# A change to a kernel

A Trainium2 kernel in raw Bass. Each change is traced through the code before it is run; then its result is given, and at the end why.

## The inputs

From the reference program:

~~~python
kernel_name = 'mk_vit_tower_postln_d1_tok_img1024_r4_734a75'
~~~

The reference program's inputs, by name, type and shape:

~~~text
x: float32 [32, 3, 96, 96]
L0_tok_W: float32 [256, 768]
L0_tok_b: float32 [256]
L0_tok_cls_token: float32 [1, 1, 256]
L0_tok_pos_embedding: float32 [1, 37, 256]
L0_attn_Wp: float32 [256, 40]
L0_attn_bp: float32 [40]
L0_attn_Wv: float32 [256, 256]
L0_attn_Wo: float32 [256, 256]
L0_ffn_ln_gamma: float32 [256]
L0_ffn_ln_beta: float32 [256]
L0_ffn_fc1_q: int32 [256, 1024]
L0_ffn_fc1_scales: float32 [2, 1024]
L0_ffn_fc1_bias: float32 [1024]
L0_ffn_fc2_q: int32 [1024, 256]
L0_ffn_fc2_scales: float32 [8, 256]
L0_ffn_fc2_bias: float32 [256]
~~~

## The kernel

This version passes the check below.

~~~python
from contextlib import ExitStack
import concourse.bass as bass
from concourse import mybir
ALU = mybir.AluOpType
ACT = mybir.ActivationFunctionType
F32 = mybir.dt.float32
BF16 = mybir.dt.bfloat16
I32 = mybir.dt.int32
EPS = 1e-5
MASKED = -16384.0
ZERO_POINT = 128.0
def vit_block(nc, x, tok_W, tok_b, cls_token, pos, Wp, bp, Wv, Wo, ln_gamma, ln_beta,
              fc1_q, fc1_scales, fc1_bias, fc2_q, fc2_scales, fc2_bias, out):
    B, C, IMG, _ = x.shape
    D, PATCH_DIM = tok_W.shape
    T = pos.shape[1]
    NP = T - 1
    PATCH = 16
    GRID = IMG // PATCH
    KT = PATCH_DIM // 128
    E2 = D // 128
    HALF = B // 2
    HR = HALF * GRID
    HD = Wp.shape[1]
    H = 8
    DEPTH = HD // H
    DH = D // H
    HQ = 128 // 32
    HG = H // HQ
    NTOK = B * T
    IT = 3
    R = IT * T
    TILES = -(-B // IT)
    CI = 8
    CHUNKS = B // CI
    CP = CI * NP
    F = fc1_q.shape[1]
    FB = F // 128
    FQ = FB // 2
    G1, G2 = fc1_scales.shape[0], fc2_scales.shape[0]
    PARTS = 3
    HALF_PATCH = PATCH * IMG // 2
    KEEP_BUSY = {"before the weights": 10, "before the first half": 2, "before the second half": 3}
    FIRST = NTOK % 128
    OUTS = 1 + NTOK // 128
    PAIR = 2 * 128
    OUT_AT = {1: 0, 2: 1, 3: 2, 4: 3, 5: 4, 7: 5, 8: 6, 9: 7, 10: 8}
    TURN_AT = {2: 0, 3: 1, 4: 2, 5: 3, 6: 4, 8: 5, 9: 6, 10: 7, 11: 8}
    HIDDEN_AT = {3: 0, 5: 1, 8: 2, 10: 3}
    SECOND_HALF_AT = {5: 1, 8: 3, 10: 5}
    BOTH_HALVES_AT = {4: 0, 6: 2, 9: 4, 11: 6}
    FIRST_HALF_AT = {4: 1, 7: 3, 9: 5}
    LAST = 11
    NA, NB = 4, 8
    SIGNS = NA + NB
    FIRST_SIGN = 2
    def images(t):
        return min(IT, B - t * IT)
    def rows(t):
        return images(t) * T
    def there(t):
        return 0 <= t < TILES
    def width(b):
        return 128 if b else FIRST
    def first_token(b):
        return FIRST + 128 * (b - 1) if b else 0
    def tokens_of(b):
        return slice(first_token(b), first_token(b) + width(b))
    def in_pair(b):
        at = width(b - 1) if b % 2 else 0
        return slice(at, at + width(b))
    def pair_width(p):
        return width(2 * p) + width(2 * p + 1)
    with ExitStack() as ctx:
        def sb(name, shape, dt=F32):
            return ctx.enter_context(nc.sbuf_tensor(name, shape, dt))
        def ps(name, shape):
            return ctx.enter_context(nc.psum_tensor(name, shape, F32))
        def sem(name):
            return ctx.enter_context(nc.semaphore(name))
        bank_s = ps("bank_s", [128, 4, 512])
        bank_p = ps("bank_p", [128, 512])
        bank_w = ps("bank_w", [128, 512])
        bank_o = ps("bank_o", [128, 512])
        bank_z = ps("bank_z", [128, 512])
        vec_bank = bank_s[:, 1, 3 * HR:512]
        ident = sb("ident", [128, 128])
        allowed = sb("allowed", [128, IT, T])
        ones_keys = sb("ones_keys", [128, DH])
        weight_row = sb("weight_row", [1, HQ, NA, NB])
        weight_col = sb("weight_col", [128, 1])
        var_scale = sb("var_scale", [128, 3])
        var_shift = sb("var_shift", [128, 3])
        exponents = sb("exponents", [128, 3])
        quarter_eps = sb("quarter_eps", [128, 1])
        half_power = sb("half_power", [128, 1])
        x_rows = sb("x_rows", [HR, 2 * C, PATCH * IMG])
        x_pat = sb("x_pat", [HR, 2, GRID, PATCH * PATCH])
        xT = sb("xT", [128, KT, 2, GRID, HR])
        w_rows = sb("w_rows", [128, E2, PATCH_DIM])
        wT = sb("wT", [128, KT, D])
        pos_rows = sb("pos_rows", [T, D])
        N_VEC = 4 * E2 + FB
        vec_rows = sb("vec_rows", [N_VEC, 128])
        vec_cols = sb("vec_cols", [128, N_VEC])
        tokb_col, cls_col, gamma_col, beta_col = (vec_cols[:, i * E2:(i + 1) * E2] for i in range(4))
        b1_col = vec_cols[:, 4 * E2:N_VEC]
        posb = sb("posb", [128, E2, T])
        hT = sb("hT", [128, E2, NTOK])
        wvp = sb("wvp", [128, E2, D + HD])
        signs = sb("signs", [128, H, SIGNS])
        phi = sb("phi", [128, H, NA * NB])
        phi_q = sb("phi_q", [128, HG, R])
        phi_k = sb("phi_k", [128, HG, R])
        probs = sb("probs", [128, HQ, HG, R])
        values = [sb(f"values{i}", [128, D]) for i in range(2)]
        recip = sb("recip", [128, HG, R])
        ctxT = sb("ctxT", [128, E2, NTOK])
        wo = sb("wo", [128, E2, D])
        stats = sb("stats", [128, 6])
        mv = sb("mv", [128, 2])
        var3 = sb("var3", [128, 3])
        rstd3 = sb("rstd3", [128, 3])
        undo = sb("undo", [128, 1])
        n2 = [sb(f"n2_{i}", [128, D]) for i in range(2)]
        carry = [sb(f"carry{i}", [128, D]) for i in range(4)]
        hnT = [sb(f"hnT{i}", [128, E2, PAIR]) for i in range(2)]
        q1 = sb("q1", [128, G1, F], I32)
        q2 = sb("q2", [128, G2, D], I32)
        s1 = sb("s1", [128, G1, F])
        s2 = sb("s2", [128, G2, D])
        w1 = sb("w1", [128, G1, F])
        w2 = sb("w2", [128, G2, D])
        BIAS = 32 * PARTS
        bias_f = sb("bias_f", [BIAS, HD])
        bias_rest = sb("bias_rest", [BIAS, HD])
        bias_mid = sb("bias_mid", [BIAS, HD], BF16)
        bias_parts = sb("bias_parts", [BIAS, HD], BF16)
        each_token = sb("each_token", [BIAS, R], BF16)
        b2 = sb("b2", [128, D])
        b2_quarter = sb("b2_quarter", [128, D])
        act2 = sb("act2", [128, FB, PAIR])
        res = sb("res", [128, D])
        fstats = sb("fstats", [128, 6])
        fmv = sb("fmv", [128, 2])
        fvar = sb("fvar", [128, 1])
        frstd = sb("frstd", [128, 1])
        fin = [sb(f"fin{i}", [128, D]) for i in range(2)]
        w_in = [sem(f"w_in{i}") for i in range(C)]
        x0_in = [sem(f"x0_in{i}") for i in range(2)]
        x_in = [sem(f"x_in{i}") for i in range(2 * C)]
        vec_in, pos_in, bias_in, b2_in = sem("vec_in"), sem("pos_in"), sem("bias_in"), sem("b2_in")
        wvp_in, wo_in = sem("wvp_in"), sem("wo_in")
        q1_in, q2_in, s1_in, s2_in = sem("q1_in"), sem("q2_in"), sem("s1_in"), sem("s2_in")
        ident_set, weight_set, consts, bias_step = sem("ident_set"), sem("weight_set"), sem("consts"), sem("bias_step")
        b2_ready = sem("b2_ready")
        wT_psum, wT_ready = sem("wT_psum"), sem("wT_ready")
        vec_psum, vec_ready, posb_step, cls_ready = sem("vec_psum"), sem("vec_ready"), sem("posb_step"), sem("cls_ready")
        x_pat_ready = sem("x_pat_ready")
        xT_psum, xT_dve, xT_act = sem("xT_psum"), sem("xT_dve"), sem("xT_act")
        tok_psum, hT_ready = sem("tok_psum"), sem("hT_ready")
        dequant = sem("dequant")
        proj_psum, signs_ready, values_ready = sem("proj_psum"), sem("signs_ready"), sem("values_ready")
        pairs_step, phi_ready, phi_psum = sem("pairs_step"), sem("phi_ready"), sem("phi_psum")
        phi_copied = sem("phi_copied")
        score_psum, exp_ready, probs_ready, ctx_psum = sem("score_psum"), sem("exp_ready"), sem("probs_ready"), sem("ctx_psum")
        recip_ready, ctxT_ready = sem("recip_ready"), sem("ctxT_ready")
        attn_psum, stats_ready, mv_ready, var3_ready = sem("attn_psum"), sem("stats_ready"), sem("mv_ready"), sem("var3_ready")
        rstd3_ready, n2_ready = sem("rstd3_ready"), sem("n2_ready")
        carry_step, n2T_psum, hnT_ready = sem("carry_step"), sem("n2T_psum"), sem("hnT_ready")
        y_psum, act_ready, z_psum = sem("y_psum"), sem("act_ready"), sem("z_psum")
        res_ready, fstats_ready, fmv_ready = sem("res_ready"), sem("fstats_ready"), sem("fmv_ready")
        fvar_ready, frstd_ready, fin_ready = sem("fvar_ready"), sem("frstd_ready"), sem("fin_ready")
        stored = [sem(f"stored{i}") for i in range(2)]
        N_VEC_IN, N_WVP_IN = 5, 2
        N_CONST = 13
        out_flat = out.rearrange("b t d -> (b t) d")
        w_by_channel = tok_W.rearrange("(e p) (c k) -> c p e k", p=128, c=C)
        def chunk_of(t):
            return (min(B, (t + 1) * IT) - 1) // CI
        def columns(t):
            return slice(t * R, t * R + rows(t))
        def image_rows(ap, n):
            return ap.rearrange("p (b t) -> p b t", t=n)
        def by_group(ap, n):
            return ap.rearrange("p (g n) -> p g n", g=HG)[:, :, 0:n]
        def z_bank(b):
            return bank_w if b == OUTS - 1 else bank_z
        def hidden_block(p, j):
            return bank_s[:, j, :].rearrange("p (i n) -> p i n", i=2)[:, :, 0:pair_width(p)]
        def first_half_bank(chunk, e):
            return ((bank_p, bank_o), (bank_z, bank_w))[chunk][e]
        block = ctx.enter_context(nc.Block())
        @block.sync
        def _(sp):
            def x_block(n):
                half, c = divmod(n, C)
                src = x[half * HALF:(half + 1) * HALF, c].rearrange("b (g i) w -> b g (i w)", i=PATCH)
                sp.dma_start(x_rows[:, n, :], src).then_inc(x_in[n], 16)
            def weight_part(c):
                sp.dma_start(w_rows[:, :, c * 256:(c + 1) * 256], w_by_channel[c]).then_inc(w_in[c], 16)
            top = x[0:HALF, 0].rearrange("b (g o i) w -> b g o (i w)", o=2, i=PATCH // 2)
            for ih in range(2):
                sp.dma_start(x_rows[:, 0, ih * HALF_PATCH:(ih + 1) * HALF_PATCH], top[:, :, ih]).then_inc(x0_in[ih], 16)
            weight_part(1)
            x_block(1)
            weight_part(2)
            x_block(2)
            pos_flat = pos.rearrange("o t d -> (o t) d")
            sp.dma_start(pos_rows[0:32], pos_flat[0:32]).then_inc(pos_in, 16)
            sp.dma_start(pos_rows[32:T], pos_flat[32:T]).then_inc(pos_in, 16)
            sp.dma_start(wvp[:, :, 0:D], Wv.rearrange("(e p) n -> p e n", p=128)).then_inc(wvp_in, 16)
            sp.dma_start(wvp[:, :, D:D + HD], Wp.rearrange("(e p) n -> p e n", p=128)).then_inc(wvp_in, 16)
            for c in range(C):
                x_block(C + c)
            sp.dma_start(wo[:], Wo.rearrange("(e p) n -> p e n", p=128)).then_inc(wo_in, 16)
            sp.dma_start(q1[:], fc1_q.rearrange("(g p) n -> p g n", p=128)).then_inc(q1_in, 16)
            sp.dma_start(s1[:].rearrange("p g n -> p (g n)"),
                         fc1_scales.rearrange("(o g) n -> o (g n)", o=1).broadcast_to([128, G1 * F])).then_inc(s1_in, 16)
            sp.dma_start(q2[:], fc2_q.rearrange("(g p) n -> p g n", p=128)).then_inc(q2_in, 16)
            sp.dma_start(s2[:].rearrange("p g n -> p (g n)"),
                         fc2_scales.rearrange("(o g) n -> o (g n)", o=1).broadcast_to([128, G2 * D])).then_inc(s2_in, 16)
            for b in range(OUTS):
                sp.wait_ge(fin_ready, b + 1)
                sp.dma_start(out_flat[tokens_of(b), :], fin[b % 2][0:width(b), :]).then_inc(stored[b % 2], 16)
            sp.wait_ge(stored[0], 16 * ((OUTS + 1) // 2))
            sp.wait_ge(stored[1], 16 * (OUTS // 2))
        @block.gpsimd
        def _(pool):
            pool.memset(ident[:], 1.0).then_inc(ident_set, 1)
            def bias_step_done(ins):
                ins.then_inc(bias_step, 1)
            bias_step_done(pool.memset(bias_f[:], 0.0))
            pool.wait_ge(ident_set, 1)
            pool.affine_select(out=ident[:], in_=ident[:], compare_op=ALU.is_equal, fill=0.0, base=0,
                               pattern=[[-1, 128]], channel_multiplier=1).then_inc(ident_set, 1)
            by_b = weight_row[:].rearrange("o i a b -> o (i a) b")
            pool.memset(weight_row[:], 1 / 32).then_inc(weight_set, 1)
            pool.wait_ge(weight_set, 1)
            pool.memset(by_b[:, :, 1:7].rearrange("o r (b s) -> o r b s", s=3)[:, :, :, 0], 3 / 32).then_inc(weight_set, 1)
            pool.memset(by_b[:, :, 0], 7 / 32).then_inc(weight_set, 1)
            pool.memset(by_b[:, :, 3], 15 / 32).then_inc(weight_set, 1)
            pool.wait_ge(weight_set, 4)
            pool.memset(weight_row[:, :, 1:3, 3], 31 / 32).then_inc(weight_set, 1)
            def const(ins):
                ins.then_inc(consts, 1)
            const(pool.memset(signs[:], 1.0))
            const(pool.memset(each_token[:], 1.0))
            const(pool.memset(ones_keys[:], 1.0))
            const(pool.memset(allowed[:], 1.0))
            const(pool.memset(var_scale[:], 1 + EPS))
            const(pool.memset(var_shift[:], EPS * EPS))
            const(pool.memset(exponents[:], -0.5))
            const(pool.memset(quarter_eps[:], EPS / 4))
            const(pool.memset(half_power[:], -0.5))
            pool.wait_ge(consts, 9)
            const(pool.memset(var_scale[:, 0:1], 1.0))
            const(pool.memset(var_shift[:, 0:1], EPS))
            const(pool.memset(exponents[:, 2:3], 0.5))
            allowed_step = pool.affine_select(out=allowed[:], in_=allowed[:], compare_op=ALU.is_ge, fill=0.0, base=0,
                                              pattern=[[-T, IT], [0, T]], channel_multiplier=1)
            allowed_step.then_inc(bias_step, 1)
            pool.wait_ge(bias_in, PARTS * 16)
            pool.wait_ge(bias_step, 2)
            bias_step_done(pool.tensor_copy(bias_parts[:], bias_f[:]))
            pool.wait_ge(bias_step, 3)
            bias_step_done(pool.tensor_tensor(bias_rest[:], bias_f[:], bias_parts[:], ALU.subtract))
            pool.wait_ge(bias_step, 4)
            bias_step_done(pool.tensor_copy(bias_mid[:], bias_rest[:]))
            pool.wait_ge(bias_step, 5)
            bias_step_done(pool.tensor_copy(bias_parts[32:64], bias_mid[32:64]))
            pool.wait_ge(bias_step, 6)
            bias_step_done(pool.tensor_tensor(bias_parts[64:96], bias_rest[64:96], bias_mid[64:96], ALU.subtract))
            pool.wait_ge(bias_step, 7)
            const(pool.affine_select(out=allowed[:], in_=allowed[:], compare_op=ALU.is_ge, fill=0.0, base=0,
                                     pattern=[[T, IT], [1, T]], channel_multiplier=-1))
            def subset_products(t):
                n = rows(t)
                pool.wait_ge(signs_ready, t + 1)
                pool.tensor_tensor(signs[0:n, :, 0], signs[0:n, :, 2], signs[0:n, :, 3], ALU.mult).then_inc(pairs_step, 1)
                s3 = signs[0:n, :, 4:5].broadcast_to([n, H, 2])
                pool.tensor_tensor(signs[0:n, :, 8:10], signs[0:n, :, 5:7], s3, ALU.mult).then_inc(pairs_step, 1)
                pool.wait_ge(pairs_step, 3 * t + 2)
                s5 = signs[0:n, :, 6:7].broadcast_to([n, H, 2])
                s4_s34 = signs[0:n, :, 5:11].rearrange("p h (a s) -> p h a s", s=3)[:, :, :, 0]
                pool.tensor_tensor(signs[0:n, :, 10:12], s4_s34, s5, ALU.mult).then_inc(pairs_step, 1)
            def norm_powers(b):
                w = width(b)
                pool.wait_ge(var3_ready, b + 1)
                pool.tensor_tensor(rstd3[0:w, :], var3[0:w, :], exponents[0:w, :], ALU.pow).then_inc(rstd3_ready, 1)
            def carry_over(b):
                w = width(b)
                pool.wait_ge(rstd3_ready, b + 1)
                pool.tensor_tensor(undo[0:w, :], rstd3[0:w, 0:1], rstd3[0:w, 2:3], ALU.mult).then_inc(carry_step, 1)
                pool.wait_ge(n2_ready, b + 1)
                pool.wait_ge(carry_step, 3 * b + 1)
                if b > 3:
                    pool.wait_ge(res_ready, b - 3)
                pool.tensor_scalar(carry[b % 4][0:w, :], n2[b % 2][0:w, :], undo[0:w, 0:1], 1.0, ALU.mult,
                                   ALU.mult).then_inc(carry_step, 1)
                pool.wait_ge(carry_step, 3 * b + 2)
                pool.tensor_tensor(carry[b % 4][0:w, :], carry[b % 4][0:w, :], b2_quarter[0:w, :], ALU.add).then_inc(carry_step, 1)
            def final_power(b):
                w = width(b)
                pool.wait_ge(fmv_ready, b + 1)
                pool.tensor_tensor(fvar[0:w], fmv[0:w, 1:2], quarter_eps[0:w], ALU.add).then_inc(fvar_ready, 1)
                pool.wait_ge(fvar_ready, b + 1)
                pool.tensor_tensor(frstd[0:w], fvar[0:w], half_power[0:w], ALU.pow).then_inc(frstd_ready, 1)
            subset_products(0)
            for a in range(LAST + 1):
                if there(a + 1):
                    subset_products(a + 1)
                if a == 0:
                    pool.wait_ge(b2_in, 16)
                    pool.tensor_scalar(b2_quarter[:], b2[:], 0.25, 1.0, ALU.mult, ALU.mult).then_inc(b2_ready, 1)
                    pool.wait_ge(b2_ready, 1)
                if a in SECOND_HALF_AT:
                    final_power(SECOND_HALF_AT[a])
                if a in BOTH_HALVES_AT:
                    final_power(BOTH_HALVES_AT[a])
                if a in OUT_AT:
                    norm_powers(OUT_AT[a])
                    carry_over(OUT_AT[a])
            norm_powers(OUTS - 1)
            carry_over(OUTS - 1)
            for b in range(OUTS - 3, OUTS):
                final_power(b)
        @block.tensor
        def _(pe):
            mm = pe.matmul
            def keep_busy(when):
                for i in range(KEEP_BUSY[when]):
                    pe.transpose(bank_z[:, (i % 4) * 128:(i % 4 + 1) * 128], ident[:], ident[:])
            def turn_weight(c):
                pe.wait_ge(w_in[c], 16)
                if c > 0:
                    pe.wait_ge(xT_act, c)
                for i in range(2):
                    for e in range(E2):
                        last = pe.transpose(bank_s[:, 2 + i, e * 128:(e + 1) * 128],
                                            w_rows[:, e, (2 * c + i) * 128:(2 * c + i + 1) * 128], ident[:])
                last.then_inc(wT_psum, 1)
            def turn_vectors():
                pe.wait_ge(vec_in, 16 * N_VEC_IN)
                pe.wait_ge(pos_in, 2 * 16)
                pe.wait_ge(weight_set, 5)
                pe.wait_ge(xT_dve, 2)
                for e in range(E2):
                    pe.transpose(vec_bank[:, e * T:(e + 1) * T], pos_rows[:, e * 128:(e + 1) * 128], ident[0:T, 0:T])
                at = E2 * T
                pe.transpose(vec_bank[:, at:at + N_VEC], vec_rows[:], ident[0:N_VEC, 0:N_VEC])
                pe.transpose(vec_bank[:, at + N_VEC:at + N_VEC + 1], weight_row[:].rearrange("o i a b -> o (i a b)"),
                             ident[0:1, 0:1]).then_inc(vec_psum, 1)
            def turn_block(n):
                for ih in range(2):
                    if n == 0:
                        keep_busy("before the second half" if ih else "before the first half")
                    pe.wait_ge(x_pat_ready, n + 2 if n > 0 else ih + 1)
                    if n == 2 and ih == 0:
                        pe.wait_ge(posb_step, 1 + E2)
                    if n > 0:
                        pe.wait_ge(xT_act if ih else xT_dve, n)
                    if n < C and ih == 1:
                        pe.wait_ge(wT_ready, n + 1)
                    for g in range(GRID):
                        last = pe.transpose(bank_s[:, 2 * ih + g // 3, (g % 3) * HR:(g % 3 + 1) * HR],
                                            x_pat[:, n % 2, g, ih * 128:(ih + 1) * 128], ident[0:HR, 0:HR])
                    last.then_inc(xT_psum, 1)
            def patches(k, c):
                half, part = divmod(c, CHUNKS // 2)
                at = part * CI * GRID
                return xT[:, k, half, :, at:at + CI * GRID]
            def project_channel(n, c, outputs=range(E2)):
                pe.wait_ge(wT_ready, n + 1)
                for e in outputs:
                    for k in (2 * n, 2 * n + 1):
                        if c == 0 and e == 0:
                            pe.wait_ge(xT_act if k % 2 else xT_dve, n + 1)
                        last = mm(first_half_bank(c, e)[:, 0:CP], wT[:, k, e * 128:(e + 1) * 128], patches(k, c),
                                  start=(k == 0), stop=(k == KT - 1))
                    if n == C - 1:
                        last.then_inc(tok_psum, 1)
            def project(c, e, turn=None):
                for k in range(KT):
                    if turn is not None and k == KT - 2:
                        turn_normed(turn)
                    if e == 0 and c == 2 and k >= KT - 2:
                        pe.wait_ge(xT_act if k % 2 else xT_dve, 2 * C)
                    last = mm(bank_z[:, 0:CP], wT[:, k, e * 128:(e + 1) * 128], patches(k, c), start=(k == 0),
                              stop=(k == KT - 1))
                last.then_inc(tok_psum, 1)
            def values_and_signs(t):
                n = rows(t)
                pe.wait_ge(hT_ready, E2 * (chunk_of(t) + 1))
                pe.wait_ge(cls_ready, E2)
                if t == 0:
                    pe.wait_ge(wvp_in, 16 * N_WVP_IN)
                    pe.wait_ge(posb_step, E2)
                    pe.wait_ge(consts, 2)
                    pe.wait_ge(bias_step, 7)
                else:
                    pe.wait_ge(phi_copied, t)
                mm(bank_p[0:n, 0:D + HD], hT[:, 0, columns(t)], wvp[:, 0, :], start=True, stop=False)
                mm(bank_p[0:n, 0:D + HD], hT[:, 1, columns(t)], wvp[:, 1, :], start=False, stop=False)
                mm(bank_p[0:n, D:D + HD], each_token[:, 0:n], bias_parts[:], start=False, stop=True).then_inc(proj_psum, 1)
            def turn_phi(t):
                n = rows(t)
                pe.wait_ge(phi_ready, t + 1)
                pe.wait_ge(values_ready, t + 1)
                flat = phi[:].rearrange("p h s -> p (h s)")
                for g in range(HG):
                    last = pe.transpose(bank_p[:, g * R:g * R + n], flat[0:n, g * 128:(g + 1) * 128], ident[0:n, 0:n])
                last.then_inc(phi_psum, 1)
            def score(t):
                n = rows(t)
                pe.wait_ge(phi_copied, t + 1)
                if t == 0:
                    pe.wait_ge(xT_act, 2 * C - 1)
                    pe.wait_ge(xT_dve, 2 * C - 1)
                else:
                    pe.wait_ge(exp_ready, t)
                if t == 1:
                    pe.wait_ge(xT_act, 2 * C)
                    pe.wait_ge(xT_dve, 2 * C)
                if t - 1 in HIDDEN_AT:
                    pe.wait_ge(act_ready, 4 * HIDDEN_AT[t - 1] + 4)
                for g in range(HG):
                    for i in range(HQ):
                        last = mm(bank_s[0:n, i, g * R:g * R + n], phi_k[32 * i:32 * (i + 1), g, 0:n],
                                  phi_q[32 * i:32 * (i + 1), g, 0:n], start=True, stop=True)
                last.then_inc(score_psum, 1)
            def weigh(t):
                n = rows(t)
                pe.wait_ge(probs_ready, t + 1)
                if t == 0:
                    pe.wait_ge(hT_ready, 2 * E2)
                else:
                    pe.wait_ge(ctxT_ready, t)
                for g in range(HG):
                    for i in range(HQ):
                        h = HQ * g + i
                        mm(bank_w[32 * i:32 * (i + 1), g * R:g * R + n], values[t % 2][0:n, h * DH:(h + 1) * DH],
                           probs[0:n, i, g, 0:n], start=True, stop=True)
                sums = by_group(bank_w[:, HG * R:2 * HG * R], n)
                for i in range(HQ):
                    last = mm(sums[32 * i:32 * (i + 1)], ones_keys[0:n, :], probs[0:n, i, :, 0:n], start=True, stop=True)
                last.then_inc(ctx_psum, 1)
            def attention_out(b):
                w = width(b)
                done = (first_token(b) + w - 1) // R + 1
                if b > 0:
                    pe.wait_ge(hnT_ready, b)
                for e in range(E2):
                    mm(bank_o[0:w, e * 128:(e + 1) * 128], hT[:, e, tokens_of(b)], ident[:], start=(e == 0), stop=False,
                       is_transpose=True)
                pe.wait_ge(ctxT_ready, done)
                if b == 0:
                    pe.wait_ge(wo_in, 16)
                mm(bank_o[0:w, 0:D], ctxT[:, 0, tokens_of(b)], wo[:, 0, :], start=False, stop=False)
                mm(bank_o[0:w, 0:D], ctxT[:, 1, tokens_of(b)], wo[:, 1, :], start=False, stop=True).then_inc(attn_psum, 1)
            def turn_normed(b):
                w = width(b)
                pe.wait_ge(n2_ready, b + 1)
                for e in range(E2):
                    last = pe.transpose(bank_o[:, e * 128:e * 128 + w], n2[b % 2][0:w, e * 128:(e + 1) * 128], ident[0:w, 0:w])
                last.then_inc(n2T_psum, 1)
            def hidden(p, j):
                n = pair_width(p)
                if j == 0:
                    pe.wait_ge(hnT_ready, 2 * p + 2)
                    if p == 0:
                        pe.wait_ge(dequant, 1)
                        pe.wait_ge(exp_ready, 4)
                    elif p == 1:
                        pe.wait_ge(exp_ready, 6)
                    elif p == 2:
                        pe.wait_ge(exp_ready, 9)
                    else:
                        pe.wait_ge(exp_ready, TILES)
                if p == OUTS // 2 - 1:
                    pe.wait_ge(act_ready, 4 * (p - 1) + j + 1)
                block = hidden_block(p, j)
                for i in range(2):
                    f = 2 * j + i
                    for e in range(E2):
                        last = mm(block[:, i], w1[:, e, f * 128:(f + 1) * 128], hnT[p % 2][:, e, 0:n], start=(e == 0),
                                  stop=(e == E2 - 1))
                last.then_inc(y_psum, 1)
            def feed_forward_out(b, q):
                w = width(b)
                pe.wait_ge(act_ready, 4 * (b // 2) + 2 * q + 2)
                if q == 0 and 0 < b < OUTS - 1:
                    pe.wait_ge(res_ready, b)
                if b == OUTS - 1:
                    pe.wait_ge(ctxT_ready, TILES)
                if b == 0:
                    pe.wait_ge(dequant, 2 + q)
                    pe.wait_ge(hT_ready, E2 * CHUNKS)
                for f in range(q * FQ, (q + 1) * FQ):
                    if b == OUTS - 3 and f == FB - 2:
                        turn_normed(OUTS - 1)
                    last = mm(z_bank(b)[0:w, 0:D], act2[:, f, in_pair(b)], w2[:, f, :], start=(f == 0), stop=(f == FB - 1))
                last.then_inc(z_psum, 1)
            pe.wait_ge(ident_set, 2)
            keep_busy("before the weights")
            turn_weight(0)
            turn_block(0)
            project_channel(0, 0)
            project_channel(0, 1)
            turn_weight(1)
            turn_block(1)
            project_channel(1, 0)
            turn_vectors()
            turn_weight(2)
            project_channel(1, 1)
            turn_block(2)
            project_channel(2, 0)
            turn_block(C)
            values_and_signs(0)
            turn_block(C + 1)
            project_channel(2, 1, outputs=(0,))
            for a in range(LAST):
                turn_phi(a)
                if a == 0:
                    project_channel(2, 1, outputs=(1,))
                if there(a - 1):
                    weigh(a - 1)
                score(a)
                if there(a + 1):
                    values_and_signs(a + 1)
                if a in TURN_AT and a != 2:
                    turn_normed(TURN_AT[a])
                if a == 0:
                    pe.wait_ge(exp_ready, 1)
                    turn_block(C + 2)
                    pe.wait_ge(hT_ready, E2 + 1)
                    project(2, 0)
                if a == 1:
                    pe.wait_ge(hT_ready, 2 * E2 + 1)
                    project(2, 1)
                if a == 2:
                    pe.wait_ge(hT_ready, 3 * E2)
                    project(3, 0, turn=TURN_AT[a])
                if a == 3:
                    pe.wait_ge(hT_ready, 3 * E2 + 1)
                    project(3, 1)
                if a in SECOND_HALF_AT:
                    feed_forward_out(SECOND_HALF_AT[a], 1)
                if a in HIDDEN_AT:
                    for j in range(4):
                        hidden(HIDDEN_AT[a], j)
                if a in BOTH_HALVES_AT:
                    feed_forward_out(BOTH_HALVES_AT[a], 0)
                    feed_forward_out(BOTH_HALVES_AT[a], 1)
                if a in BOTH_HALVES_AT and a in OUT_AT:
                    attention_out(OUT_AT[a])
                if a in FIRST_HALF_AT:
                    feed_forward_out(FIRST_HALF_AT[a], 0)
                if a in OUT_AT and a not in BOTH_HALVES_AT:
                    attention_out(OUT_AT[a])
            weigh(TILES - 1)
            feed_forward_out(OUTS - 4, 0)
            turn_normed(OUTS - 2)
            feed_forward_out(OUTS - 4, 1)
            attention_out(OUTS - 1)
            feed_forward_out(OUTS - 3, 0)
            feed_forward_out(OUTS - 3, 1)
            for j in range(4):
                hidden(OUTS // 2 - 1, j)
            for b in (OUTS - 2, OUTS - 1):
                feed_forward_out(b, 0)
                feed_forward_out(b, 1)
        @block.scalar
        def _(act):
            act.dma_start(w_rows[:, :, 0:256], w_by_channel[0]).then_inc(w_in[0], 16)
            for i, vec in enumerate((tok_b.rearrange("(e p) -> e p", p=128),
                                     cls_token.rearrange("o q (e p) -> (o q e) p", p=128),
                                     ln_gamma.rearrange("(e p) -> e p", p=128),
                                     ln_beta.rearrange("(e p) -> e p", p=128))):
                act.dma_start(vec_rows[i * E2:(i + 1) * E2], vec).then_inc(vec_in, 16)
            act.dma_start(vec_rows[4 * E2:N_VEC], fc1_bias.rearrange("(f p) -> f p", p=128)).then_inc(vec_in, 16)
            act.wait_ge(bias_step, 1)
            for part in range(PARTS):
                act.dma_start(bias_f[32 * part:32 * part + 1], bp.rearrange("(o n) -> o n", o=1)).then_inc(bias_in, 16)
            act.preload_act_table(ACT.Exp)
            act.dma_start(b2[:], fc2_bias.rearrange("(o n) -> o n", o=1).broadcast_to([128, D])).then_inc(b2_in, 16)
            def weight_columns(c):
                act.wait_ge(wT_psum, c + 1)
                act.activation(wT[:, 2 * c:2 * c + 2, :], bank_s[:, 2:4, 0:D], ACT.Copy).then_inc(wT_ready, 1)
            def x_columns(n):
                act.wait_ge(xT_psum, 2 * n + 2)
                half, c = divmod(n, C)
                act.activation(xT[:, 2 * c + 1, half].rearrange("p (a g) r -> p a (g r)", a=2),
                               bank_s[:, 2:4, 0:3 * HR], ACT.Copy).then_inc(xT_act, 1)
            def signs_of(t):
                n = rows(t)
                act.wait_ge(proj_psum, t + 1)
                if t > 0:
                    act.wait_ge(phi_ready, t)
                else:
                    act.wait_ge(consts, 1)
                act.activation(signs[0:n, :, FIRST_SIGN:FIRST_SIGN + DEPTH],
                               bank_p[0:n, D:D + HD].rearrange("p (h d) -> p h d", d=DEPTH), ACT.Tanh,
                               scale=0.5).then_inc(signs_ready, 1)
            def values_of(t):
                n = rows(t)
                if t > 1:
                    act.wait_ge(ctx_psum, t - 1)
                act.activation(values[t % 2][0:n, :], bank_p[0:n, 0:D], ACT.Copy).then_inc(values_ready, 1)
            def phi_columns(t):
                n = rows(t)
                act.wait_ge(phi_psum, t + 1)
                if t > 0:
                    act.wait_ge(score_psum, t)
                act.activation(phi_q[:, :, 0:n], by_group(bank_p[:, 0:HG * R], n), ACT.Copy)
                act.activation(phi_k[:, :, 0:n], by_group(bank_p[:, 0:HG * R], n), ACT.Copy,
                               scale=weight_col[:, 0:1]).then_inc(phi_copied, 1)
            def exponentials(t):
                n = rows(t)
                act.wait_ge(score_psum, t + 1)
                if t > 0:
                    act.wait_ge(ctx_psum, t)
                scores = bank_s[0:n, :, 0:HG * R].rearrange("p i (g q) -> p i g q", g=HG)
                act.activation(probs[0:n, :, :, 0:n], scores[:, :, :, 0:n], ACT.Exp, scale=1.0 / DEPTH).then_inc(exp_ready, 1)
            def silu_of(p, j):
                act.wait_ge(y_psum, 4 * p + j + 1)
                if p > 0:
                    act.wait_ge(z_psum, 4 * p)
                for i in range(2):
                    f = 2 * j + i
                    last = act.activation(act2[:, f, 0:pair_width(p)], hidden_block(p, j)[:, i], ACT.Silu,
                                          bias=b1_col[:, f:f + 1])
                last.then_inc(act_ready, 1)
            def normed_columns(b):
                w = width(b)
                act.wait_ge(n2T_psum, b + 1)
                if b > 3:
                    act.wait_ge(y_psum, 4 * (b // 2 - 1))
                for e in range(E2):
                    last = act.activation(hnT[b // 2 % 2][:, e, in_pair(b)], bank_o[:, e * 128:e * 128 + w], ACT.Identity,
                                          scale=gamma_col[:, e:e + 1], bias=beta_col[:, e:e + 1])
                last.then_inc(hnT_ready, 1)
            for n in range(C):
                weight_columns(n)
                x_columns(n)
            act.wait_ge(vec_ready, 1)
            x_columns(C)
            signs_of(0)
            values_of(0)
            x_columns(C + 1)
            for a in range(LAST):
                phi_columns(a)
                if a - 1 in HIDDEN_AT:
                    act.preload_act_table(ACT.Exp)
                exponentials(a)
                if there(a + 1):
                    signs_of(a + 1)
                    values_of(a + 1)
                if a == 0:
                    x_columns(C + 2)
                if a in TURN_AT:
                    normed_columns(TURN_AT[a])
                if a in HIDDEN_AT:
                    act.preload_act_table(ACT.Silu)
                    for j in range(4):
                        silu_of(HIDDEN_AT[a], j)
            for b in (OUTS - 2, OUTS - 1):
                normed_columns(b)
            for j in range(4):
                silu_of(OUTS // 2 - 1, j)
        @block.vector
        def _(dve):
            tt, ts, stt = dve.tensor_tensor, dve.tensor_scalar, dve.scalar_tensor_tensor
            def by_patch(n):
                dve.wait_ge(x_in[n], 16)
                if n >= 2:
                    dve.wait_ge(xT_psum, 2 * n - 2)
                dve.tensor_copy(x_pat[:, n % 2].rearrange("p g (i j) -> p g i j", i=PATCH),
                                x_rows[:, n, :].rearrange("p (i g j) -> p g i j", i=PATCH, g=GRID)).then_inc(x_pat_ready, 1)
            def by_half_patch(ih):
                dve.wait_ge(x0_in[ih], 16)
                dve.tensor_copy(x_pat[:, 0, :, ih * 128:(ih + 1) * 128].rearrange("p g (i j) -> p g i j", i=PATCH // 2),
                                x_rows[:, 0, ih * HALF_PATCH:(ih + 1) * HALF_PATCH].rearrange(
                                    "p (i g j) -> p g i j", i=PATCH // 2, g=GRID)).then_inc(x_pat_ready, 1)
            def x_columns(n):
                dve.wait_ge(xT_psum, 2 * n + 1)
                half, c = divmod(n, C)
                dve.tensor_copy(xT[:, 2 * c, half].rearrange("p (a g) r -> p a (g r)", a=2),
                                bank_s[:, 0:2, 0:3 * HR]).then_inc(xT_dve, 1)
            def position_columns():
                dve.wait_ge(vec_psum, 1)
                at = E2 * T
                dve.tensor_copy(vec_cols[:], vec_bank[:, at:at + N_VEC]).then_inc(posb_step, 1)
                dve.tensor_copy(weight_col[:], vec_bank[:, at + N_VEC:at + N_VEC + 1]).then_inc(vec_ready, 1)
                dve.wait_ge(posb_step, 1)
                for e in range(E2):
                    ts(posb[:, e, 1:T], vec_bank[:, e * T + 1:(e + 1) * T], tokb_col[:, e:e + 1], None, ALU.add)
                    tt(posb[:, e, 0:1], vec_bank[:, e * T:e * T + 1], cls_col[:, e:e + 1], ALU.add).then_inc(posb_step, 1)
            def class_tokens():
                dve.wait_ge(posb_step, 1 + E2)
                for e in range(E2):
                    dve.tensor_copy(image_rows(hT[:, e, :], T)[:, :, 0], posb[:, e, 0:1].broadcast_to([128, B])).then_inc(cls_ready, 1)
            def tokens(c, e):
                dve.wait_ge(tok_psum, E2 * c + e + 1)
                bank = first_half_bank(c, e) if c < 2 else bank_z
                of_chunk = image_rows(hT[:, e, c * CI * T:(c + 1) * CI * T], T)[:, :, 1:T]
                found = bank[:, 0:CP].rearrange("p (j b i) -> p b i j", j=GRID, i=GRID)
                where = posb[:, e, 1:T].rearrange("p (o i j) -> p o i j", o=1, j=GRID)
                tt(of_chunk.rearrange("p b (i j) -> p b i j", j=GRID), found,
                   where.broadcast_to([128, CI, GRID, GRID]), ALU.add).then_inc(hT_ready, 1)
            def products(t):
                n = rows(t)
                dve.wait_ge(pairs_step, 3 * t + 3)
                if t > 0:
                    dve.wait_ge(phi_psum, t)
                tt(phi[0:n].rearrange("p h (a b) -> p h a b", a=NA),
                   signs[0:n, :, 0:NA].rearrange("p h (a o) -> p h a o", o=1).broadcast_to([n, H, NA, NB]),
                   signs[0:n, :, NA:SIGNS].rearrange("p h (o b) -> p h o b", o=1).broadcast_to([n, H, NA, NB]),
                   ALU.mult).then_inc(phi_ready, 1)
            def keep_allowed(t):
                n = rows(t)
                if t == 0:
                    dve.wait_ge(consts, N_CONST)
                dve.wait_ge(exp_ready, t + 1)
                by_head = probs[0:n].rearrange("p i g q -> p (i g) q")[:, :, 0:n]
                keep = allowed[0:n].rearrange("p (o b) q -> p o (b q)", o=1)[:, :, 0:n]
                tt(by_head, by_head, keep.broadcast_to([n, H, n]), ALU.mult).then_inc(probs_ready, 1)
            def normalise_ctx(t):
                n = rows(t)
                dve.wait_ge(ctx_psum, t + 1)
                dve.reciprocal(recip[:, :, 0:n], by_group(bank_w[:, HG * R:2 * HG * R], n)).then_inc(recip_ready, 1)
                dve.wait_ge(recip_ready, t + 1)
                tt(ctxT[:, :, columns(t)], by_group(bank_w[:, 0:HG * R], n), recip[:, :, 0:n], ALU.mult).then_inc(ctxT_ready, 1)
            def normalise(b):
                w = width(b)
                dve.wait_ge(attn_psum, b + 1)
                dve.bn_stats(stats[0:w, :], bank_o[0:w, 0:D]).then_inc(stats_ready, 1)
                dve.wait_ge(stats_ready, b + 1)
                dve.bn_aggr(mv[0:w, :], stats[0:w, :]).then_inc(mv_ready, 1)
                dve.wait_ge(mv_ready, b + 1)
                if b > 0:
                    dve.wait_ge(rstd3_ready, b)
                stt(out=var3[0:w, :], in0=var_scale[0:w, :], scalar=mv[0:w, 1:2], in1=var_shift[0:w, :], op0=ALU.mult,
                    op1=ALU.add).then_inc(var3_ready, 1)
            def normed(b):
                w = width(b)
                dve.wait_ge(rstd3_ready, b + 1)
                if b > 1:
                    dve.wait_ge(n2T_psum, b - 1)
                    dve.wait_ge(carry_step, 3 * (b - 2) + 2)
                ts(n2[b % 2][0:w, :], bank_o[0:w, 0:D], mv[0:w, 0:1], rstd3[0:w, 1:2], ALU.subtract, ALU.mult).then_inc(n2_ready, 1)
            def residual(b):
                w = width(b)
                dve.wait_ge(z_psum, 2 * b + 2)
                dve.wait_ge(carry_step, 3 * b + 3)
                if b > 0:
                    dve.wait_ge(fin_ready, b)
                stt(out=res[0:w, :], in0=z_bank(b)[0:w, 0:D], scalar=0.25, in1=carry[b % 4][0:w, :], op0=ALU.mult,
                    op1=ALU.add).then_inc(res_ready, 1)
            def measure_residual(b):
                w = width(b)
                dve.wait_ge(res_ready, b + 1)
                dve.bn_stats(fstats[0:w, :], res[0:w, :]).then_inc(fstats_ready, 1)
                dve.wait_ge(fstats_ready, b + 1)
                dve.bn_aggr(fmv[0:w, :], fstats[0:w, :]).then_inc(fmv_ready, 1)
            def final(b):
                w = width(b)
                dve.wait_ge(frstd_ready, b + 1)
                if b > 1:
                    dve.wait_ge(stored[b % 2], 16 * (b // 2))
                ts(fin[b % 2][0:w, :], res[0:w, :], fmv[0:w, 0:1], frstd[0:w, 0:1], ALU.subtract, ALU.mult).then_inc(fin_ready, 1)
            def first_weights():
                dve.wait_ge(q1_in, 16)
                dve.wait_ge(s1_in, 16)
                stt(out=w1[:], in0=q1[:], scalar=-ZERO_POINT, in1=s1[:], op0=ALU.add, op1=ALU.mult).then_inc(dequant, 1)
            def second_weights(q):
                dve.wait_ge(q2_in, 16)
                dve.wait_ge(s2_in, 16)
                groups = slice(q * G2 // 2, (q + 1) * G2 // 2)
                stt(out=w2[:, groups, :], in0=q2[:, groups, :], scalar=-ZERO_POINT, in1=s2[:, groups, :], op0=ALU.add,
                    op1=ALU.mult).then_inc(dequant, 1)
            by_half_patch(0)
            by_half_patch(1)
            x_columns(0)
            by_patch(1)
            x_columns(1)
            by_patch(2)
            position_columns()
            x_columns(2)
            class_tokens()
            by_patch(C)
            tokens(0, 0)
            tokens(0, 1)
            x_columns(C)
            by_patch(C + 1)
            products(0)
            x_columns(C + 1)
            tokens(1, 0)
            by_patch(C + 2)
            tokens(1, 1)
            for a in range(LAST):
                if there(a - 1):
                    normalise_ctx(a - 1)
                keep_allowed(a)
                if there(a + 1):
                    products(a + 1)
                if a == 0:
                    x_columns(C + 2)
                    tokens(2, 0)
                if a == 1:
                    tokens(2, 1)
                    first_weights()
                if a == 2:
                    tokens(3, 0)
                    second_weights(0)
                if a == 3:
                    tokens(3, 1)
                    second_weights(1)
                if a in SECOND_HALF_AT:
                    residual(SECOND_HALF_AT[a])
                    measure_residual(SECOND_HALF_AT[a])
                if a in SECOND_HALF_AT:
                    final(SECOND_HALF_AT[a])
                if a in BOTH_HALVES_AT:
                    residual(BOTH_HALVES_AT[a])
                    measure_residual(BOTH_HALVES_AT[a])
                if a in OUT_AT:
                    normalise(OUT_AT[a])
                if a in BOTH_HALVES_AT:
                    final(BOTH_HALVES_AT[a])
                if a in OUT_AT:
                    normed(OUT_AT[a])
            normalise_ctx(TILES - 1)
            residual(OUTS - 4)
            measure_residual(OUTS - 4)
            normalise(OUTS - 1)
            final(OUTS - 4)
            normed(OUTS - 1)
            residual(OUTS - 3)
            measure_residual(OUTS - 3)
            final(OUTS - 3)
            for b in (OUTS - 2, OUTS - 1):
                residual(b)
                measure_residual(b)
                final(b)
_INS = ["x", "L0_tok_W", "L0_tok_b", "L0_tok_cls_token", "L0_tok_pos_embedding", "L0_attn_Wp", "L0_attn_bp",
        "L0_attn_Wv", "L0_attn_Wo", "L0_ffn_ln_gamma", "L0_ffn_ln_beta", "L0_ffn_fc1_q", "L0_ffn_fc1_scales",
        "L0_ffn_fc1_bias", "L0_ffn_fc2_q", "L0_ffn_fc2_scales", "L0_ffn_fc2_bias"]
def kernel(**inputs):
    import numpy as np
    import concourse.bacc as bacc
    from concourse.bass_utils import run_bass_kernel_spmd
    nc = bacc.Bacc("TRN2", target_bir_lowering=False, num_devices=1)
    arrays, args = {}, []
    for name in _INS:
        a = np.ascontiguousarray(inputs[name])
        arrays[f"in_{name}"] = a
        args.append(nc.dram_tensor(f"in_{name}", a.shape, mybir.dt.from_np(a.dtype), kind="ExternalInput").ap())
    B = inputs["x"].shape[0]
    _, T, D = inputs["L0_tok_pos_embedding"].shape
    args.append(nc.dram_tensor("out_0", (B, T, D), F32, kind="ExternalOutput").ap())
    vit_block(nc, *args)
    r = run_bass_kernel_spmd(nc, [arrays], core_ids=[0])
    return r.results[0]["out_0"]
~~~

## The check

Each version is built for the chip and then run in the instruction-level simulator with its race detector on. The run must end, and the outputs must be finite and agree with the reference within bounds. A version can fail by a data race, a semaphore race, a deadlock, NaN or inf, wrong values, a read of memory that it has not written, or a refusal by the build. The simulator fills memory that was never written with NaN and refuses most reads of bytes that still belong to an earlier tile.

## Change 1, to the kernel above

~~~diff
--- before.py
+++ after.py
@@ -94,6 +94,7 @@
         exponents = sb("exponents", [128, 3])
         quarter_eps = sb("quarter_eps", [128, 1])
         half_power = sb("half_power", [128, 1])
+        stacked = sb("stacked", [128, 32])
         x_rows = sb("x_rows", [HR, 2 * C, PATCH * IMG])
         x_pat = sb("x_pat", [HR, 2, GRID, PATCH * PATCH])
         xT = sb("xT", [128, KT, 2, GRID, HR])
@@ -140,6 +141,7 @@
         b2 = sb("b2", [128, D])
         b2_quarter = sb("b2_quarter", [128, D])
         act2 = sb("act2", [128, FB, PAIR])
+        z_parts = sb("z_parts", [128, D])
         res = sb("res", [128, D])
         fstats = sb("fstats", [128, 6])
         fmv = sb("fmv", [128, 2])
@@ -169,6 +171,7 @@
         rstd3_ready, n2_ready = sem("rstd3_ready"), sem("n2_ready")
         carry_step, n2T_psum, hnT_ready = sem("carry_step"), sem("n2T_psum"), sem("hnT_ready")
         y_psum, act_ready, z_psum = sem("y_psum"), sem("act_ready"), sem("z_psum")
+        z_parts_ready, z_summed, stacked_set = sem("z_parts_ready"), sem("z_summed"), sem("stacked_set")
         res_ready, fstats_ready, fmv_ready = sem("res_ready"), sem("fstats_ready"), sem("fmv_ready")
         fvar_ready, frstd_ready, fin_ready = sem("fvar_ready"), sem("frstd_ready"), sem("fin_ready")
         stored = [sem(f"stored{i}") for i in range(2)]
@@ -185,7 +188,7 @@
         def by_group(ap, n):
             return ap.rearrange("p (g n) -> p g n", g=HG)[:, :, 0:n]
         def z_bank(b):
-            return bank_w if b == OUTS - 1 else bank_z
+            return bank_w if b in (0, OUTS - 1) else bank_z
         def hidden_block(p, j):
             return bank_s[:, j, :].rearrange("p (i n) -> p i n", i=2)[:, :, 0:pair_width(p)]
         def first_half_bank(chunk, e):
@@ -316,10 +319,14 @@
                     pool.wait_ge(b2_ready, 1)
                 if a in SECOND_HALF_AT:
                     final_power(SECOND_HALF_AT[a])
-                if a in BOTH_HALVES_AT:
+                first_z = BOTH_HALVES_AT.get(a) == 0
+                if a in BOTH_HALVES_AT and not first_z:
                     final_power(BOTH_HALVES_AT[a])
                 if a in OUT_AT:
                     norm_powers(OUT_AT[a])
+                if first_z:
+                    final_power(0)
+                if a in OUT_AT:
                     carry_over(OUT_AT[a])
             norm_powers(OUTS - 1)
             carry_over(OUTS - 1)
@@ -436,6 +443,8 @@
                     pe.wait_ge(hT_ready, 2 * E2)
                 else:
                     pe.wait_ge(ctxT_ready, t)
+                if BOTH_HALVES_AT.get(t) == 0:
+                    pe.wait_ge(res_ready, 1)
                 for g in range(HG):
                     for i in range(HQ):
                         h = HQ * g + i
@@ -486,16 +495,28 @@
                         last = mm(block[:, i], w1[:, e, f * 128:(f + 1) * 128], hnT[p % 2][:, e, 0:n], start=(e == 0),
                                   stop=(e == E2 - 1))
                 last.then_inc(y_psum, 1)
+            def first_feed_forward_out():
+                pe.wait_ge(act_ready, 4)
+                pe.wait_ge(dequant, 3)
+                pe.wait_ge(hT_ready, E2 * CHUNKS)
+                for r in range(FB // 4):
+                    for i in range(4):
+                        last = mm(bank_z[32 * i:32 * i + FIRST, 0:D], act2[:, 4 * r + i, in_pair(0)], w2[:, 4 * r + i, :],
+                                  start=(r == 0), stop=(r == FB // 4 - 1))
+                    last.then_inc(z_psum, 1)
+            def sum_first_z():
+                pe.wait_ge(stacked_set, 4)
+                pe.wait_ge(z_parts_ready, 1)
+                mm(bank_w[0:FIRST, 0:D], stacked[:], z_parts[:], start=True, stop=True).then_inc(z_summed, 1)
             def feed_forward_out(b, q):
                 w = width(b)
                 pe.wait_ge(act_ready, 4 * (b // 2) + 2 * q + 2)
-                if q == 0 and 0 < b < OUTS - 1:
+                if q == 0 and b == 1:
+                    pe.wait_ge(z_parts_ready, 1)
+                if q == 0 and 1 < b < OUTS - 1:
                     pe.wait_ge(res_ready, b)
                 if b == OUTS - 1:
                     pe.wait_ge(ctxT_ready, TILES)
-                if b == 0:
-                    pe.wait_ge(dequant, 2 + q)
-                    pe.wait_ge(hT_ready, E2 * CHUNKS)
                 for f in range(q * FQ, (q + 1) * FQ):
                     if b == OUTS - 3 and f == FB - 2:
                         turn_normed(OUTS - 1)
@@ -549,11 +570,16 @@
                 if a in HIDDEN_AT:
                     for j in range(4):
                         hidden(HIDDEN_AT[a], j)
-                if a in BOTH_HALVES_AT:
+                first_z = BOTH_HALVES_AT.get(a) == 0
+                if first_z:
+                    first_feed_forward_out()
+                elif a in BOTH_HALVES_AT:
                     feed_forward_out(BOTH_HALVES_AT[a], 0)
                     feed_forward_out(BOTH_HALVES_AT[a], 1)
                 if a in BOTH_HALVES_AT and a in OUT_AT:
                     attention_out(OUT_AT[a])
+                if first_z:
+                    sum_first_z()
                 if a in FIRST_HALF_AT:
                     feed_forward_out(FIRST_HALF_AT[a], 0)
                 if a in OUT_AT and a not in BOTH_HALVES_AT:
@@ -660,6 +686,9 @@
                     x_columns(C + 2)
                 if a in TURN_AT:
                     normed_columns(TURN_AT[a])
+                if BOTH_HALVES_AT.get(a) == 0:
+                    act.wait_ge(z_psum, 2)
+                    act.activation(z_parts[:], bank_z[:, 0:D], ACT.Copy).then_inc(z_parts_ready, 1)
                 if a in HIDDEN_AT:
                     act.preload_act_table(ACT.Silu)
                     for j in range(4):
@@ -751,7 +780,10 @@
                 ts(n2[b % 2][0:w, :], bank_o[0:w, 0:D], mv[0:w, 0:1], rstd3[0:w, 1:2], ALU.subtract, ALU.mult).then_inc(n2_ready, 1)
             def residual(b):
                 w = width(b)
-                dve.wait_ge(z_psum, 2 * b + 2)
+                if b == 0:
+                    dve.wait_ge(z_summed, 1)
+                else:
+                    dve.wait_ge(z_psum, 2 * b + 2)
                 dve.wait_ge(carry_step, 3 * b + 3)
                 if b > 0:
                     dve.wait_ge(fin_ready, b)
@@ -779,6 +811,10 @@
                 groups = slice(q * G2 // 2, (q + 1) * G2 // 2)
                 stt(out=w2[:, groups, :], in0=q2[:, groups, :], scalar=-ZERO_POINT, in1=s2[:, groups, :], op0=ALU.add,
                     op1=ALU.mult).then_inc(dequant, 1)
+            dve.wait_ge(ident_set, 2)
+            for i in range(4):
+                some = slice(32 * i, 32 * (i + 1))
+                dve.tensor_copy(stacked[some, :], ident[some, some]).then_inc(stacked_set, 1)
             by_half_patch(0)
             by_half_patch(1)
             x_columns(0)
@@ -821,14 +857,19 @@
                     measure_residual(SECOND_HALF_AT[a])
                 if a in SECOND_HALF_AT:
                     final(SECOND_HALF_AT[a])
-                if a in BOTH_HALVES_AT:
+                first_z = BOTH_HALVES_AT.get(a) == 0
+                if a in BOTH_HALVES_AT and not first_z:
                     residual(BOTH_HALVES_AT[a])
                     measure_residual(BOTH_HALVES_AT[a])
                 if a in OUT_AT:
                     normalise(OUT_AT[a])
+                if first_z:
+                    residual(0)
+                    measure_residual(0)
+                    normed(OUT_AT[a])
                 if a in BOTH_HALVES_AT:
                     final(BOTH_HALVES_AT[a])
-                if a in OUT_AT:
+                if a in OUT_AT and not first_z:
                     normed(OUT_AT[a])
             normalise_ctx(TILES - 1)
             residual(OUTS - 4)
~~~

### Trace

1. The hunks in order.
 - `stacked` [128,32], `z_parts` [128,256] and semaphores `z_parts_ready`, `z_summed`, `stacked_set` are added.
 - `z_bank(0)` becomes `bank_w`.
 - Pool: at the trip with block 0, `final_power(0)` moves after `norm_powers`.
 - PE: `weigh(4)` gains `res_ready >= 1`. `first_feed_forward_out` writes `bank_z` in four 32-partition strips, and `sum_first_z` writes `bank_w`. `feed_forward_out(1,0)` waits on `z_parts_ready` instead of `res_ready`; the b == 0 waits leave it.
 - ACT: copies `bank_z` into `z_parts`.
 - DVE: `residual(0)` waits on `z_summed`; `stacked` is built at the start; block 0's residual moves after `normalise`, with `normed` before `final(0)`.

2. Sizes. `project(3, ...)` is the last chunk, so CHUNKS = 4 and B = 32. The constants fit GRID = 6, T = 37, R = 111, TILES = 11, D = 256, FB = 8. NTOK = 32*37 = 1184, so FIRST = 1184 % 128 = 32 and OUTS = 10. `BOTH_HALVES_AT` has 0 only at a = 4, where `OUT_AT[4]` = 3, `TURN_AT[4]` = 2 and `FIRST_HALF_AT[4]` = 1.

3. Does `stacked` hold the right bytes in time? DVE waits `ident_set >= 2`, reached by the memset and the `affine_select`, neither of which waits on DVE. Four copies take `ident[some, some]` to partitions 32i..32i+31, starting in the same quadrant on both sides. So stacked[32i+k, m] = 1 when k = m, on all 128 partitions. PE waits `stacked_set >= 4`, and DVE alone increments it. Closed.

4. The strips. With r = 0 and 1, i = 0..3, the output is `bank_z[32 * i:32 * i + FIRST, 0:D]`, partitions 0-31, 32-63, 64-95, 96-127. The stationary `act2[:, 4 * r + i, in_pair(0)]` is 128 x 32, and `w2[:, 4 * r + i, :]` covers groups 0..7 once. Four groups are open in one bank, each with start at r = 0: does one start wipe another's bits? The Trainium skill's PSUM page says the cleared region is the bank times the quadrants written, and groups in different quadrants are independent. Each strip is exactly one quadrant, so r = 1 accumulates onto its own r = 0. The same page allows different column tiles in one bank on disjoint partitions. All rows use K = 128, so no two row tiles meet. N = 256 fp32 fits a bank.

5. Were the removed waits kept? `act_ready >= 4` covers all eight silu blocks of pair 0; `dequant >= 3` covers `w1` and both halves of `w2`; `hT_ready >= 8` covers the last DVE read of `bank_z` by `tokens(3,1)`. All three are met by DVE and ACT work in trip 3.

6. Counts on `z_psum`. One increment per r gives 2 for block 0, as two half calls gave before. `residual(1)` still needs 4, and `silu_of(1, j)` still needs 4, so act2 is not overwritten before blocks 0 and 1 are read. ACT's `wait_ge(z_psum, 2)` is met by the i = 3 matmul of r = 1. The TensorE page states matmuls complete in program order, so all strips have landed. The copy reads all 128 partitions, all written.

7. `bank_z` reuse: may `feed_forward_out(1,0)` overwrite it while ACT reads? It waits `z_parts_ready >= 1`, incremented by that copy. Block 2 waits `res_ready >= 2`, which `residual(1)` supplies. Closed.

8. `bank_w`: `sum_first_z` writes `bank_w[0:FIRST, 0:D]`, where `weigh(3)` left its context and part of its sums. Could DVE still be in `normalise_ctx(3)`? There is no such wait in `sum_first_z`, but `attention_out(3)` precedes it on PE. That has first_token 288, w 128, done = 415 // 111 + 1 = 4, so it waits `ctxT_ready >= 4`. That increment is on the last reader of `bank_w`; the reciprocal was waited for by DVE before it. The next writer, `weigh(4)` in trip 5, waits `res_ready >= 1`, incremented by the only reader of the sum. Its own matmuls each start and stop, so old bits do no harm. Block 9's use waits `ctxT_ready >= 11`. Closed.

9. Value: out[m] = sum over i of z_parts[32i+m], which is all eight f groups for token m. `residual(0)` then reads `z_bank(0)` = `bank_w` with 32 rows, one PSUM input, and `carry[0]` from SBUF. Only the summation order changes.

10. Deadlock in trip 4.
 - PE: turn_phi(4), weigh(3), score(4), values_and_signs(5), turn_normed(2), strips, attention_out(3), sum, feed_forward_out(1,0).
 - ACT: phi_columns(4), exponentials(4), signs and values of 5, normed_columns(2), copy. `attention_out(3)` needs `hnT_ready >= 3` from normed_columns(2), issued before the copy's wait, which needs only strips.
 - DVE: normalise_ctx(3), keep_allowed(4), products(5), normalise(3) after `attn_psum >= 4`, residual(0) after `z_summed`, measure, normed(3), final(0).
 - Pool: subset_products(5), norm_powers(3) after `var3_ready >= 4`, final_power(0) after `fmv_ready >= 1`, carry_over(3) after `n2_ready >= 4`.
 Each wait points to something earlier in this order: normed(3) needs `rstd3_ready >= 4` from norm_powers(3), and final(0) needs `frstd_ready >= 1`, before carry_over(3). In trip 5 PE's turn_phi needs `phi_ready >= 6` from products(5), ahead of residual(0). No cycle.

11. State between the reordered parts. Is `mv` or `var3` disturbed between normalise(3) and normed(3)? residual and measure touch `res`, `fstats`, `fmv` only. `bank_o` is held until `turn_normed(3)`, which waits `n2_ready >= 4`. `res` is rewritten by residual(1), which waits `fin_ready >= 1`. `carry[0]` is rewritten by carry_over(4), which waits `res_ready >= 1` as b - 3. At Pool's a = 11 the lookup gives 6, so the old path runs.

12. Does dropping `res_ready` from block 1's first half uncover something else? Only that call runs on PE before `weigh(4)`, which takes the same wait; it writes `bank_z` only. Nothing uncovered.

13. Space: growth is 128 + 1024 bytes. The tensors come to about 199 KB (decimal) before, led by `x_rows` 36,864, `xT` 27,648 and the six weight buffers 49,152; about 200.3 KB after, against about 212,800 usable. Over 12,000 bytes remain. No PSUM tensor is added, and about 75 semaphores stand against the 256 on the core, of which some are reserved.

14. Weighing: no fault remains. The riskiest new access is `sum_first_z` writing `bank_w` without its own guard against `normalise_ctx(3)`; `pe.wait_ge(ctxT_ready, done)` with done = 4 in the preceding `attention_out(3)` closes it. The four open accumulation groups in one bank come second and rest on the quadrant rule. The forecast is that the version passes.

Verdict before the run: it passes the check (chance of passing: 93 in 100).

### Result

The version passed the check.

## Why change 1 passed

A near version failed with a data race:

~~~text
RaceCondition: Serialization hazard (Pool instruction with Q7 core 2 reading SBUF partitions 32-47 then Pool instruction with Q7 core 0 reading SBUF partitions 32-47): the earlier instruction is Pool instruction #32 and engine Pool is only synchronized with Pool instructions through #31 when the current instruction issues; two Q7 cores both reading, or both writing, the same 16 SBUF partitions at the same time can corrupt data and hang the Pool engine (seen on trn2 hardware). Make the Pool engine wait for the earlier instruction's completion before it issues the current one.
Earlier instruction:
[cut]
~~~

From that version to this one:

~~~diff
--- before.py
+++ after.py
@@ -310,7 +310,4 @@
                 pool.wait_ge(fvar_ready, b + 1)
                 pool.tensor_tensor(frstd[0:w], fvar[0:w], half_power[0:w], ALU.pow).then_inc(frstd_ready, 1)
-            for i in range(4):
-                some = slice(32 * i, 32 * (i + 1))
-                pool.tensor_copy(stacked[some, :], ident[some, some]).then_inc(stacked_set, 1)
             subset_products(0)
             for a in range(LAST + 1):
@@ -815,4 +812,8 @@
                 stt(out=w2[:, groups, :], in0=q2[:, groups, :], scalar=-ZERO_POINT, in1=s2[:, groups, :], op0=ALU.add,
                     op1=ALU.mult).then_inc(dequant, 1)
+            dve.wait_ge(ident_set, 2)
+            for i in range(4):
+                some = slice(32 * i, 32 * (i + 1))
+                dve.tensor_copy(stacked[some, :], ident[some, some]).then_inc(stacked_set, 1)
             by_half_patch(0)
             by_half_patch(1)
~~~

The place that broke in the near version is the building of `stacked`. There Pool ran four `pool.tensor_copy(stacked[some, :], ident[some, some])` with `some` starting at 0, 32, 64 and 96, and no wait before or between them.

The message supplies the rule: two Q7 cores reading, or both writing, the same 16 partitions at once is a hazard, and Pool must wait for the earlier instruction's completion. Cores are counted from the operand's start partition. For an operand starting at 0 that spans the partitions, core 2 has 32-47; for one starting at 32, core 0 has them. The message's pair is therefore the `allowed` `affine_select` that ends the setup, followed by the copy with `some` = 32..63. The earlier instruction is cut, so its name is not shown, but the code leaves no other: `pool.wait_ge(bias_step, 7)` covers the bias steps before it, and the copy starting at 0 ends at partition 31. A `then_inc(stacked_set, 1)` on each copy does not make Pool wait.

In this version the copies are `dve.tensor_copy` after `dve.wait_ge(ident_set, 2)`. VectorE has no Q7 cores, input and output start in the same quadrant, and PE still waits `stacked_set` >= 4.

The other risk, `sum_first_z` overwriting `bank_w`, is closed by `pe.wait_ge(ctxT_ready, done)` with done = 4 in `attention_out(3)`; the four strips each own one quadrant of `bank_z`.

The trace in hindsight. Steps 3, 4 and 8 decided it: DVE builds `stacked`, each strip has its own quadrant, and `bank_w` is drained first. Step 3 checked who writes `stacked` and when, but not why the engine matters, which the near run shows.

Step 12 is false: "Only that call runs on PE before `weigh(4)`". After `feed_forward_out(1, 0)` in trip 4, PE runs `turn_phi(5)` before `weigh(4)`; that writes `bank_p`, so the conclusion stands.

The pass settles the doubts about the four open groups and the trip-4 wait order in the simulator; a chip run is not run.

To carry over. When small per-quadrant copies are added on Pool, check that Pool waits for each earlier Pool instruction touching the same partitions from a different start partition; an increment alone does not order them.
